# Routing plan: row offsets of the slot-tile schedule computed from list starts directly, with fewer dependent VectorE steps

A Trainium2 kernel in raw Bass, reviewed for correctness before it was run.

## The reference

~~~python
import numpy as np
import jax
import jax.numpy as jnp
def _softmax(x, axis=-1):
    return jax.nn.softmax(x, axis=axis)
def _gelu(x):
    return jax.nn.gelu(x, approximate=True)
def _silu(x):
    return jax.nn.silu(x)
def _sigmoid(x):
    return jax.nn.sigmoid(x)
def _layernorm(x, axis=-1, eps=1e-05):
    m = jnp.mean(x, axis=axis, keepdims=True)
    v = jnp.var(x, axis=axis, keepdims=True)
    return (x - m) / jnp.sqrt(v + eps)
def _scatter_add(tgt, idx, src, axis=0):
    return tgt.at[idx].add(src)
def _segment_sum(src, seg, n):
    return jax.ops.segment_sum(src, seg, n)
kernel_name = 'mk_conv_attn_hybrid_d2_conv_nchw512_r2_e72106'
def setup_inputs(seed: int=0):
    np.random.seed(seed)
    _w = jnp.asarray
    def _rec_inputs():
        import jax
        import jax.numpy as jnp
        _gk = jax.random.key(seed)
        x = 7.22e-05 + 1 * jax.random.normal(jax.random.fold_in(_gk, 1), (4, 256, 32, 32), jnp.float32)
        return x
    x = _rec_inputs()
    def _L0_conv_setup():
        import jax, jax.numpy as jnp
        import numpy as np
        B, C, H, W = (4, 256, 32, 32)
        C8 = C // 8
        key = jax.random.key(seed)
        ks = jax.random.split(key, 8)
        s = 0.02
        return {'x': jax.random.normal(ks[0], (B, C, H, W), dtype=jnp.float32), 'wq': jax.random.normal(ks[1], (C8, C), dtype=jnp.float32) * s, 'bq': jax.random.normal(ks[2], (C8,), dtype=jnp.float32) * s, 'wk': jax.random.normal(ks[3], (C8, C), dtype=jnp.float32) * s, 'bk': jax.random.normal(ks[4], (C8,), dtype=jnp.float32) * s, 'wv': jax.random.normal(ks[5], (C, C), dtype=jnp.float32) * s, 'bv': jax.random.normal(ks[6], (C,), dtype=jnp.float32) * s, 'gamma': jax.random.normal(ks[7], (1,), dtype=jnp.float32)}
    _L0_conv_all = _L0_conv_setup()
    _L0_conv_in = {k: v for k, v in _L0_conv_all.items() if k in ('wq', 'bq', 'wk', 'bk', 'wv', 'bv', 'gamma')}
    del _L0_conv_all
    def _L1_attn_setup():
        import jax, jax.numpy as jnp
        import numpy as np
        B, N, D_IN, D_OUT = (8, 1024, 256, 256)
        MEM_SIZE = 32
        def make_memory(num_steps, memory_size_internal):
            i = jnp.arange(num_steps)[:, None]
            j = jnp.arange(num_steps)[None, :]
            diff = i - j
            band = (diff > 0) & (diff <= memory_size_internal - 1)
            return jnp.where(band, diff, 0).astype(jnp.float32)
        key = jax.random.key(seed)
        k1, k2, k3, k4 = jax.random.split(key, 4)
        limit = float(np.sqrt(6.0 / (D_IN + D_OUT)))
        return {'input_data': jax.random.normal(k1, (B, N, D_IN), dtype=jnp.float32), 'W1': jax.random.uniform(k2, (D_IN, D_OUT), minval=-limit, maxval=limit, dtype=jnp.float32), 'W2': jax.random.uniform(k3, (D_IN, D_OUT), minval=-limit, maxval=limit, dtype=jnp.float32), 'bias': jax.random.normal(k4, (D_OUT,), dtype=jnp.float32)}
    _L1_attn_all = _L1_attn_setup()
    _L1_attn_in = {k: v for k, v in _L1_attn_all.items() if k in ('W1', 'W2', 'bias')}
    del _L1_attn_all
    def _L1_ffn_setup():
        import jax, jax.numpy as jnp
        import numpy as np
        TOP_K = 2
        key = jax.random.key(seed)
        k1, k2, k3, k4 = jax.random.split(key, 4)
        B, S, d = (4, 1024, 256)
        E, H = (32, 64)
        x = jax.random.normal(k1, (B, S, d), dtype=jnp.float32)
        expert_sel = jax.random.normal(k2, (E, d), dtype=jnp.float32) / np.sqrt(d).astype(np.float32)
        keys = jax.random.normal(k3, (E, d, H), dtype=jnp.float32) / np.sqrt(d).astype(np.float32)
        values = jax.random.normal(k4, (E, H, d), dtype=jnp.float32) / np.sqrt(E * H).astype(np.float32)
        return {'x': x, 'expert_sel': expert_sel, 'keys': keys, 'values': values}
    _L1_ffn_all = _L1_ffn_setup()
    _L1_ffn_in = {k: v for k, v in _L1_ffn_all.items() if k in ('expert_sel', 'keys', 'values')}
    del _L1_ffn_all
    return {'x': x, 'L0_conv_wq': _L0_conv_in['wq'], 'L0_conv_bq': _L0_conv_in['bq'], 'L0_conv_wk': _L0_conv_in['wk'], 'L0_conv_bk': _L0_conv_in['bk'], 'L0_conv_wv': _L0_conv_in['wv'], 'L0_conv_bv': _L0_conv_in['bv'], 'L0_conv_gamma': _L0_conv_in['gamma'], 'L1_attn_W1': _L1_attn_in['W1'], 'L1_attn_W2': _L1_attn_in['W2'], 'L1_attn_bias': _L1_attn_in['bias'], 'L1_ffn_expert_sel': _L1_ffn_in['expert_sel'], 'L1_ffn_keys': _L1_ffn_in['keys'], 'L1_ffn_values': _L1_ffn_in['values']}
def reference(x, L0_conv_wq, L0_conv_bq, L0_conv_wk, L0_conv_bk, L0_conv_wv, L0_conv_bv, L0_conv_gamma, L1_attn_W1, L1_attn_W2, L1_attn_bias, L1_ffn_expert_sel, L1_ffn_keys, L1_ffn_values):
    import jax
    import jax.numpy as jnp
    def _L0_conv_ref(x, wq, bq, wk, bk, wv, bv, gamma):
        import jax, jax.numpy as jnp
        import numpy as np
        B, C, H, W = (4, 256, 32, 32)
        C8 = C // 8
        b, c, h, w = x.shape
        q = jnp.einsum('bchw,oc->bohw', x, wq) + bq[None, :, None, None]
        k = jnp.einsum('bchw,oc->bohw', x, wk) + bk[None, :, None, None]
        v = jnp.einsum('bchw,oc->bohw', x, wv) + bv[None, :, None, None]
        qf = q.reshape(b, c // 8, h * w)
        kf = k.reshape(b, c // 8, h * w)
        energy = jnp.einsum('bci,bcj->bij', qf, kf).reshape(b, h, w, h, w)
        attn = jax.nn.softmax(energy, axis=-1)
        out = jnp.einsum('bchk,bhwkv->bcwv', v, attn)
        return gamma * out + x
    def _L1_attn_ref(input_data, W1, W2, bias):
        import jax, jax.numpy as jnp
        import numpy as np
        B, N, D_IN, D_OUT = (8, 1024, 256, 256)
        MEM_SIZE = 32
        def make_memory(num_steps, memory_size_internal):
            i = jnp.arange(num_steps)[:, None]
            j = jnp.arange(num_steps)[None, :]
            diff = i - j
            band = (diff > 0) & (diff <= memory_size_internal - 1)
            return jnp.where(band, diff, 0).astype(jnp.float32)
        num_steps = input_data.shape[1]
        memory = make_memory(num_steps, MEM_SIZE + 1)
        h_hatt = jnp.einsum('nm,bmd->bnd', memory, input_data)
        h = jnp.einsum('bnd,de->bne', input_data, W1)
        h = h + jnp.einsum('bnd,de->bne', h_hatt, W2) + bias
        return h
    def _L1_ffn_ref(x, expert_sel, keys, values):
        import jax, jax.numpy as jnp
        import numpy as np
        TOP_K = 2
        B, S, d = x.shape
        E = keys.shape[0]
        xt = x.reshape(-1, d)
        T = xt.shape[0]
        sel = jax.nn.sigmoid(xt @ expert_sel.T)
        sel_val, sel_idx = jax.lax.top_k(sel, TOP_K)
        w = jnp.zeros((T, E), dtype=xt.dtype).at[jnp.arange(T)[:, None], sel_idx].add(sel_val)
        h = jax.nn.relu(jnp.einsum('td,edh->teh', xt, keys))
        out = jnp.einsum('teh,te,ehv->tv', h, w, values)
        return out.reshape(B, S, -1)
    def _gn(v, G=32, eps=1e-05):
        B_, C_, H_, W_ = v.shape
        g = v.reshape(B_, G, C_ // G, H_, W_)
        m = jnp.mean(g, axis=(2, 3, 4), keepdims=True)
        s = jnp.var(g, axis=(2, 3, 4), keepdims=True)
        return ((g - m) / jnp.sqrt(s + eps)).reshape(v.shape)
    def _ln_c(v, eps=1e-06):
        m = jnp.mean(v, axis=1, keepdims=True)
        s = jnp.var(v, axis=1, keepdims=True)
        return (v - m) / jnp.sqrt(s + eps)
    def _ln_t(v, eps=1e-05):
        m = jnp.mean(v, axis=-1, keepdims=True)
        s = jnp.var(v, axis=-1, keepdims=True)
        return (v - m) / jnp.sqrt(s + eps)
    def _to_tokens(v):
        B_, C_, H_, W_ = v.shape
        return v.reshape(B_, C_, H_ * W_).transpose(0, 2, 1)
    def _from_tokens(t, like):
        B_, C_, H_, W_ = like.shape
        return t.transpose(0, 2, 1).reshape(B_, C_, H_, W_)
    x = _L0_conv_ref(x, L0_conv_wq, L0_conv_bq, L0_conv_wk, L0_conv_bk, L0_conv_wv, L0_conv_bv, L0_conv_gamma)
    t = _to_tokens(x)
    t = t + _L1_attn_ref(_ln_t(t), L1_attn_W1, L1_attn_W2, L1_attn_bias)
    t = t + _L1_ffn_ref(_ln_t(t), L1_ffn_expert_sel, L1_ffn_keys, L1_ffn_values)
    x = _from_tokens(t, x)
    return x
_drawn_inputs = setup_inputs
def setup_inputs(seed=0):
    import zlib
    import numpy as np
    out = dict(_drawn_inputs(seed))
    spreads = {}
    factors = {'L0_conv_wq': 6.889,
     'L0_conv_bq': 8.0,
     'L0_conv_wk': 6.755,
     'L0_conv_bk': 8.0,
     'L1_attn_W1': 6.166,
     'L1_attn_bias': 6.704,
     'L1_ffn_expert_sel': 8.0,
     'L1_ffn_keys': 8.0,
     'L1_ffn_values': 8.0}
    for name, (base, spread) in spreads.items():
        noise = np.random.default_rng([zlib.crc32(name.encode()), seed]).standard_normal(out[name].shape)
        drawn = base * np.exp(spread * noise) if base else spread * noise
        out[name] = jnp.asarray(drawn.astype(out[name].dtype))
    for name, factor in factors.items():
        out[name] = (out[name] * factor).astype(out[name].dtype)
    return out
~~~

## The kernel before

This version passed the check below.

Parts that the change does not touch are left out, as marked.

~~~python
import concourse.bass as bass
from concourse import mybir
from contextlib import ExitStack
F32 = mybir.dt.float32
F32R = mybir.dt.float32r
BF16 = mybir.dt.bfloat16
I32 = mybir.dt.int32
U32 = mybir.dt.uint32
ALU = mybir.AluOpType
ACT = mybir.ActivationFunctionType
AX = mybir.AxisListType
P = 128
B, C, H, W = 4, 256, 32, 32
HW = H * W
N = B * HW
TB = HW // P
NT = N // P
CH = C // P
QK = C // 8
WT = P // H
KB = W // WT
REACH = 32
NE, HID = 32, 64
CAP = N + P
ROW = C + 4
ID, WEIGHT, MEAN = C, C + 1, C + 2
HALF = P // 2
SLOT_TILES = (2 * N // HALF + NE) // 2
MIN_FULL = (2 * N - NE * (P - 1)) // P
GROUP = 4
NB = 4
XB = 8
EARLY = 3
FIRST_BY_SP = 2
SUMS = 4
SUM_ROWS = 8
TAIL_ROWS = 6
IN_PLACE = N - TAIL_ROWS * P
BLK = 8
LN_EPS = 1e-5
PB = NE * (HALF // BLK) // P
PR = NE * BLK // P
FILL_WARM = 6
DRAIN_WARM = 3
PLAN_WARM = 8
FIRST_WARM = 9
WARM = 14
PADROW = 2 * N
S_AV, S_TURN, S_MIX, S_NORM2, S_ROUTE, S_POS, S_SEND = 1, 2, 3, 4, 5, 6, 7
LAST = S_SEND
RB = 5
END_COPY = 6
LAST_FULL = 4
Q_STEP, K_STEP = 2, 3
def attention_moe(nc, x_cm, x_tok, wqk4, bqk4, wvT, bv, gamma, w1, w2, bias, selT, keys, values, out):
    slots_d = nc.dram_tensor("slot_rows", [NE * CAP + P, ROW], F32, kind="Internal").ap()
    with ExitStack() as ctx:
        def sb(name, shape, dt=F32):
            return ctx.enter_context(nc.sbuf_tensor(name, shape, dt))
        def ps(name, shape, dt=F32):
            return ctx.enter_context(nc.psum_tensor(name, shape, dt))
        def sem(name):
            return ctx.enter_context(nc.semaphore(name))
        wqk = sb("wqk", [P, CH, 5 * QK])
        bqk = sb("bqk", [4 * QK, 2])
        wv = sb("wv", [P, CH, C])
        gbv = sb("gbv", [P, C])
        gam = sb("gam", [P, 1])
        w12_hi = sb("w12_hi", [P, CH, 2, C], F32R)
        w12_lo = sb("w12_lo", [P, CH, 2, C], F32R)
        biasb = sb("biasb", [P, C])
        sels = sb("sels", [P, CH, NE])
        keys_s = sb("keys_s", [P, CH, NE, HID])
        values_s = sb("values_s", [P, NE, C])
        ident = sb("ident", [P, P])
        band = sb("band", [P, 2 * P])
        band_r = sb("band_r", [P, 2 * P], F32R)
        upper = sb("upper", [P, P], BF16)
        ones_b = sb("ones_b", [P, P], BF16)
        ones_f = sb("ones_f", [P, 3 * NE])
        warm = sb("warm", [P, 512], BF16)
        unused = sb("unused", [P, 1])
        iota_e = sb("iota_e", [P, 3, NE])
        lbase = sb("lbase", [P, 3, NE])
        ebase = lbase[:, 0, :]
        entry = sb("entry", [P, 2])
        out_ids = sb("out_ids", [P, NT, 2])
        pad_rows = sb("pad_rows", [P, BLK, ROW])
        half_neg = sb("half_neg", [P, 1])
        xc_or_xin = sb("xc_or_xin", [P, max(2 * CH * HW, NB * GROUP * ROW)])
        xc = xc_or_xin[:, 0:2 * CH * HW].rearrange("p (b a n) -> p b a n", b=2, a=CH)
        q_s = sb("q_s", [P, 2, TB, H])
        k_s = sb("k_s", [P, 2, WT, KB, W])
        k_once = sb("k_once", [P, KB * W])
        vT = sb("vT", [P, 2, KB, C])
        xt = sb("xt", [P, 4, C])
        prob = sb("prob", [P, 2, KB * WT, W])
        gmax = sb("gmax", [P, 2, WT * KB])
        gsum = sb("gsum", [P, 2, WT * KB])
        ginv = sb("ginv", [P, 2, WT * KB])
        t1 = sb("t1", [P, 3, C])
        t1b = sb("t1b", [P, 3, C])
        squares = sb("squares", [P, C])
        eps_col = sb("eps_col", [P, 1])
        mv1 = sb("mv1", [P, 2, 2])
        rstd1 = sb("rstd1", [P, 2, 3])
        u1 = sb("u1", [P, 2, C])
        uT_hi = sb("uT_hi", [P, 2, CH, P], F32R)
        uT_lo = sb("uT_lo", [P, 2, CH, P], F32R)
        z_hi = sb("z_hi", [P, 3, C], F32R)
        z_lo = sb("z_lo", [P, 3, C], F32R)
        z_end = sb("z_end", [P, 2, C], F32R)
        band_end = sb("band_end", [P, P], F32R)
        t2 = sb("t2", [P, NT, C])
        w12 = t2[:, NT - 2 * CH:].rearrange("p (s a) n -> p s a n", s=2)
        w12_as = t2[:, NT - 2 * CH:].rearrange("p (s a) n -> p a s n", s=2)
        mv2 = sb("mv2", [P, 2, 2])
        rstd2 = sb("rstd2", [P, 2, 3])
        rows = sb("rows", [P, RB, 2, ROW])
        u2T = sb("u2T", [P, 2, CH, P])
        ex = sb("ex", [P, 2, NE])
        ex1 = sb("ex1", [P, 2, NE])
        sig = sb("sig", [P, 2, NE])
        top = sb("top", [P, 4, 8])
        topi = sb("topi", [P, 2, 8], U32)
        hot = sb("hot", [P, 2, 2, NE])
        hotb = sb("hotb", [P, 2, NE], BF16)
        seen = sb("seen", [P, NE], BF16)
        spot = sb("spot", [P, 2, NE])
        picked = sb("picked", [P, 2, 2, NE])
        slot = sb("slot", [P, RB, 2], I32)
        full_i = sb("full_i", [P, NE], I32)
        lists = sb("lists", [P, 3, NE])
        rest = sb("rest", [P, NE])
        tiles_i = sb("tiles_i", [P, NE], I32)
        tiles_f = sb("tiles_f", [P, NE])
        plan_f = t1b.rearrange("p b n -> p (b n)")
        drow = plan_f[:, 0:3 * NE]
        plan_x = xt.rearrange("p b n -> p (b n)")
        tincl, texcl = (plan_x[:, (24 + 3 * i) * NE:(27 + 3 * i) * NE] for i in range(2))
        rowt = sb("rowt", [P, 3 * NE + 1])
        next_e = sb("next_e", [P, 3, NE])
        padr = sb("padr", [P, NE])
        blk_f = sb("blk_f", [P, NE])
        blk_i = sb("blk_i", [P, NE], I32)
        pick_b = sb("pick_b", [P, PB, NE])
        pick_r = sb("pick_r", [P, PR, NE])
        off_b = sb("off_b", [P, PB])
        off_r = sb("off_r", [P, PR])
        tmp_b = plan_x[:, 0:2 * PB * NE].rearrange("p (n c e) -> p n c e", n=2, c=PB)
        tmp_r = plan_x[:, 4 * NE:4 * NE + 2 * PR * NE].rearrange("p (n c e) -> p n c e", n=2, c=PR)
        ends = plan_x[:, 8 * NE:12 * NE].rearrange("p (n e) -> p n e", n=4)
        ebase_b = sb("ebase_b", [P, 2, NE])
        eoff_r = sb("eoff_r", [P, NE])
        pad_b = sb("pad_b", [P, 2, PB])
        pad_r = sb("pad_r", [P, 2, PR])
        over_b = sb("over_b", [P, PB])
        over_r = sb("over_r", [P, PR])
        pad_b_i = sb("pad_b_i", [P, PB], I32)
        pad_r_i = sb("pad_r_i", [P, PR], I32)
        sched = sb("sched", [P, 4])
        sums = sb("sums", [P, 2])
        at_row = sb("at_row", [P, 2])
        junk = plan_x[:, 12 * NE:24 * NE].rearrange("p (n c e) -> p n c e", n=2, c=2)
        sched_i = u1[0:4, 0, 0:P].bitcast(I32)
        xin = xc_or_xin[:, 0:NB * GROUP * ROW].rearrange("p (b k r) -> p b k r", b=NB, k=GROUP)
        far = 2 * GROUP * P // C
        xin_far = t2[:, far:].rearrange("p t n -> p (t n)")[:, 0:(XB - NB) * GROUP * ROW].rearrange(
            "p (b k r) -> p b k r", b=XB - NB, k=GROUP)
        dest = sb("dest", [P, 2 * NB, GROUP], I32)
        wgt = sb("wgt", [P, 2 * NB, GROUP])
        uT = prob.rearrange("p b j v -> p b (j v)").rearrange("p b (k a n) -> p b k a n", k=GROUP, a=CH)
        kk = k_s.rearrange("p b g j v -> p b (g j v)")
        kk_two = kk[:, :, 0:GROUP * CH * HID].rearrange("p b (w a n) -> p b w a n", w=GROUP // 2, a=CH)
        kk_half = kk.rearrange("p b (k a n) -> p b k a n", k=GROUP, a=CH)
        hT = q_s.rearrange("p b t h -> p (b t h)").rearrange("p (b k n) -> p b k n", b=2, k=GROUP // 2)
        vv = rows.rearrange("p t r n -> p (t r n)")[:, 0:4 * GROUP * C // 2].rearrange(
# ... lines 178 to 182 left out
        X = ps("X", [P, 2048])
        bank = [X[:, i * 512:(i + 1) * 512] for i in range(4)] + [ps(f"bank{i}", [P, 512])[:, :] for i in range(4, 8)]
        E = X.rearrange("p (w c) -> p w c", w=WT)[:, :, 0:KB * W]
# ... lines 186 to 241 left out
        GROUPS = SLOT_TILES // GROUP
        NO_PAD_GROUPS = MIN_FULL // GROUP
        WHOLE_GROUPS = (2 * N - NE * HALF) // P // GROUP
# ... lines 245 to 297 left out
        def _(sp):
# ... lines 299 to 347 left out
            sp.wait_ge(const_done, 1)
            sp.dma_start(slots_d[NE * CAP:NE * CAP + P, :], pad_rows[:, 0, :]).then_inc(spare_done, 16)
            sp.wait_ge(spare_done, 16)
            sp.wait_ge(sched_out, 1)
            starts = [sp.alloc_register(f"start{k}") for k in range(2 * GROUP)]
            def load_group(n):
                if n == 0:
                    start = loaded(sp, starts[:FIRST_BY_SP], entries(1, n)[:, 0:2 * FIRST_BY_SP:2], NE * CAP)
                    for i in range(RB):
                        sp.wait_ge(scattered[i], 2 * 16 * len(range(i, NT, RB)))
                elif parts(n) == 1:
                    start = loaded(sp, starts[:GROUP], entries(1, n)[:, ::2], NE * CAP)
                else:
                    start = loaded(sp, starts, entries(1, n), NE * CAP)
                if n == NB:
                    sp.wait_ge(u2_copied, NT)
                if n >= XB:
                    sp.wait_ge(cols_out, 2 * (n - XB) + 2)
                    sp.wait_ge(rebuilt, n - XB + 1)
                for k in range(GROUP if n > 0 else FIRST_BY_SP):
                    if parts(n) == 1:
                        sp.dma_start(row_buffer(n)[:, k, :], slots_d[bass.ds(start[k], P), :]).then_inc(ld_rows[n % XB], 16)
                    else:
                        for r in range(2):
                            sp.dma_start(row_buffer(n)[r * HALF:(r + 1) * HALF, k, :],
                                         slots_d[bass.ds(start[2 * k + r], HALF), :]).then_inc(ld_rows[n % XB], 16)
            for n in range(GROUPS):
                if n == NO_PAD_GROUPS:
                    sp.wait_ge(pads_done, 16 * (PB + PR))
                load_group(n)
            for i in range(NB):
                sp.wait_ge(y_sent[i], sent_before(GROUPS))
            sp.dma_start(tail[:, 0], tail_rows(0)).then_inc(ld_tail[0], 16)
            sp.wait_ge(tail_added, 1)
            sp.wait_ge(stored, 16 * SUMS)
            sp.dma_start(tail_rows(0)[:, tail_half(0)], tail[:, 0, tail_half(0)]).then_inc(tail_stored, 16)
            sp.wait_ge(tail_stored, 32)
        @block.gpsimd
        def _(pool):
            g = nc.gpsimd
            g.memset(ident[:, :], 0.0).then_inc(const_raw, 1)
            g.memset(upper[:, :], 1.0).then_inc(const_raw, 1)
            g.iota(band[:, :], pattern=[[1, 2 * P]], base=0, channel_multiplier=-1,
                   allow_small_or_imprecise_dtypes=True).then_inc(const_raw, 1)
            g.memset(pad_rows[:, :, :], 0.0).then_inc(const_raw, 1)
            g.memset(half_neg[:, :], -0.5)
            g.memset(eps_col[:, :], LN_EPS)
            g.memset(ones_b[:, :], 1.0)
            g.memset(ones_f[:, :], 1.0)
            g.memset(seen[:, :], 0.0)
            g.memset(rows[:, :, 1, MEAN:MEAN + 2], 0.0)
            g.iota(iota_e[:, :, :], pattern=[[0, 3], [1, NE]], base=0, channel_multiplier=0, allow_small_or_imprecise_dtypes=True)
            g.iota(ebase[:, :], pattern=[[CAP, NE]], base=0, channel_multiplier=0, allow_small_or_imprecise_dtypes=True)
            g.iota(entry[:, :], pattern=[[P, 2]], base=0, channel_multiplier=1, allow_small_or_imprecise_dtypes=True)
            g.iota(at_row[:, :], pattern=[[HALF * P, 2]], base=0, channel_multiplier=HALF, allow_small_or_imprecise_dtypes=True)
            g.memset(rowt[:, 3 * NE:3 * NE + 1], float(NE * CAP))
            g.memset(next_e[:, :, :], 1.0).then_inc(next_step, 1)
            pool.wait_ge(next_step, 1)
            g.memset(next_e[:, 0:2, NE - 1:NE], 1.0 - NE)
            g.memset(next_e[:, 2:3, NE - 1:NE], 0.0).then_inc(next_step, 1)
            for cols, pick, per in ((PB, pick_b, HALF // BLK), (PR, pick_r, BLK)):
                g.memset(pick[:, :, :], 1.0).then_inc(pick_step, 1)
            for n, (cols, pick, per) in enumerate(((PB, pick_b, HALF // BLK), (PR, pick_r, BLK))):
                pool.wait_ge(pick_step, 2 + 2 * n)
                g.affine_select(out=pick[:, :, :], in_=pick[:, :, :], compare_op=ALU.is_ge, fill=0.0, base=0,
                                pattern=[[P, cols], [-per, NE]], channel_multiplier=1).then_inc(pick_step, 1)
                pool.wait_ge(pick_step, 3 + 2 * n)
                g.affine_select(out=pick[:, :, :], in_=pick[:, :, :], compare_op=ALU.is_ge, fill=0.0, base=per - 1,
                                pattern=[[-P, cols], [per, NE]], channel_multiplier=-1).then_inc(pick_step, 1)
            g.iota(ebase_b[:, 0, :], pattern=[[CAP // BLK - HALF // BLK, NE]], base=0, channel_multiplier=0,
                   allow_small_or_imprecise_dtypes=True)
            g.iota(ebase_b[:, 1, :], pattern=[[CAP // BLK, NE]], base=0, channel_multiplier=0,
                   allow_small_or_imprecise_dtypes=True)
            g.iota(eoff_r[:, :], pattern=[[-BLK, NE]], base=0, channel_multiplier=0, allow_small_or_imprecise_dtypes=True)
            g.iota(off_b[:, :], pattern=[[P, PB]], base=0, channel_multiplier=1, allow_small_or_imprecise_dtypes=True)
            g.iota(off_r[:, :], pattern=[[P, PR]], base=0, channel_multiplier=1, allow_small_or_imprecise_dtypes=True)
            g.iota(out_ids[:, :, :], pattern=[[P, NT], [N, 2]], base=0, channel_multiplier=1,
                   allow_small_or_imprecise_dtypes=True).then_inc(const_raw, 1)
            pool.wait_ge(const_raw, 5)
            g.affine_select(out=ident[:, :], in_=ident[:, :], compare_op=ALU.not_equal, fill=1.0, base=0,
                            pattern=[[-1, P]], channel_multiplier=1).then_inc(const_raw, 1)
            g.affine_select(out=upper[:, :], in_=upper[:, :], compare_op=ALU.is_gt, fill=0.0, base=0,
                            pattern=[[1, P]], channel_multiplier=-1).then_inc(const_raw, 1)
            g.affine_select(out=band[:, :], in_=band[:, :], compare_op=ALU.is_gt, fill=0.0, base=0,
                            pattern=[[1, 2 * P]], channel_multiplier=-1).then_inc(const_raw, 1)
            g.iota(pad_rows[:, :, ID], pattern=[[1, BLK]], base=PADROW, channel_multiplier=BLK,
                   allow_small_or_imprecise_dtypes=True).then_inc(const_raw, 1)
            pool.wait_ge(const_raw, 9)
            g.affine_select(out=band[:, :], in_=band[:, :], compare_op=ALU.is_ge, fill=0.0, base=REACH,
                            pattern=[[-1, 2 * P]], channel_multiplier=1).then_inc(const_done, 1)
            def layer_norm_factors(t, mv_t, rstd, used, ve_done, rstd_done, nmr_done):
                pool.wait_ge(ve_done, t + 1)
# ... lines 440 to 442 left out
                g.tensor_scalar(rstd[:, t % 2, 2:3], mv_t[:, 0:1], rstd[:, t % 2, 1:2], -1.0 / C,
                                ALU.mult, ALU.mult).then_inc(nmr_done, 1)
            def scatter_rows(t, r):
                g.indirect_dma_start(
# ... lines 447 to 461 left out
            def scale_by_sums(t):
                pool.wait_ge(inv_done, t + 1)
                g.tensor_tensor(prob[:, t % 2], prob[:, t % 2],
                                ginv[:, t % 2].unsqueeze(2).to_broadcast([P, WT * KB, W]), ALU.mult).then_inc(prob_done, 1)
            def first_factors(t):
                layer_norm_factors(t, mv1[:, t % 2], rstd1, u1_done, ve1_done, rstd1_done, nmr1_done)
            def second_factors(t):
                layer_norm_factors(t, mv2[:, t % 2], rstd2, u2_copied, ve2_done, rstd2_done, nmr2_done)
            for s in range(NT):
# ... lines 471 to 479 left out
                if s == 0:
                    pool.wait_ge(w_hi_done, 1)
                    g.tensor_tensor(w12_lo[:, :, :, :], w12_as, w12_hi[:, :, :, :].bitcast(F32),
                                    ALU.subtract).then_inc(w_lo_done, 1)
            def first_row(t):
                rows_complete(t)
# ... lines 486 to 504 left out
            for r in range(2):
                g.memset(hT_half[r * HID:(r + 1) * HID, :, :, (1 - r) * HALF:(2 - r) * HALF], 0.0).then_inc(zeroed, 1)
            pool.wait_ge(padr_done, 2)
            blocks_d = slots_d.rearrange("(n k) c -> n (k c)", k=BLK)
            def fill_block(c):
                g.indirect_dma_start(
                    out=blocks_d, out_offset=bass.IndirectOffsetOnAxis(ap=pad_b_i[:, c:c + 1], axis=0),
                    in_=pad_rows[:, :, :].rearrange("p k c -> p (k c)"), in_offset=None,
                    bounds_check=NE * CAP // BLK - 1, oob_is_err=False).then_inc(pads_done, 16)
            def fill_row(c):
                g.indirect_dma_start(
                    out=slots_d, out_offset=bass.IndirectOffsetOnAxis(ap=pad_r_i[:, c:c + 1], axis=0),
                    in_=pad_rows[:, 0, :], in_offset=None,
                    bounds_check=NE * CAP - 1, oob_is_err=False).then_inc(pads_done, 16)
            for c in range(PR):
                fill_row(c)
# ... lines 521 to 540 left out
        def _(act):
# ... lines 542 to 559 left out
            def squared(x, mv_t, rstd_t, t, x_done, rstd_done, mv_done, ve_done):
                act.wait_ge(x_done, t + 1)
                after(act, ve_done, t)
                a.activation(squares[:, :], x, ACT.Square, bias=mv_t[:, 0:1], scale=-float(C),
                             accum_out=mv_t[:, 1:2]).then_inc(mv_done, 1)
                act.wait_ge(mv_done, t + 1)
# ... lines 566 to 709 left out
            first_starts = [act.alloc_register(f"first_start{k}") for k in range(FIRST_BY_SP, GROUP)]
            start = loaded(act, first_starts, entries(1, 0)[:, 2 * FIRST_BY_SP::2], NE * CAP)
            for i in range(RB):
                act.wait_ge(scattered[i], 2 * 16 * len(range(i, NT, RB)))
# ... lines 714 to 737 left out
        def _(dve):
# ... lines 739 to 744 left out
            def v_evac(b, j):
# ... lines 746 to 748 left out
                v.scalar_tensor_tensor(out=vT[:, b % 2, j, :], in0=src, scalar=gam[:, 0:1], in1=gbv[:, :],
                                       op0=ALU.mult, op1=ALU.add).then_inc(v_out, 1)
            v.memset(warm[:, :], 0.0).then_inc(warm_ready, 1)
            v.memset(z_end[2 * REACH:P, :, :].bitcast(F32), 0.0)
# ... lines 753 to 756 left out
            def z_low(t):
                dve.wait_ge(z_hi_done, t + 1)
                v.tensor_tensor(z_lo[:, t % 3], z_at(t), z_hi[:, t % 3].bitcast(F32), ALU.subtract).then_inc(z_lo_done, 1)
            def first_sum(t):
                dve.wait_ge(av_mm, t + 1)
# ... lines 762 to 764 left out
                after(dve, nmr1_done, t - 1)
                v.scalar_tensor_tensor(out=t1[:, t % 3], in0=av_p, scalar=1.0, in1=xt[:, t % 4], op0=ALU.mult, op1=ALU.add,
                                       accum_out=mv1[:, t % 2, 0:1]).then_inc(t1_done, 1)
            def turned_low(t):
                dve.wait_ge(uT_hi_done, t + 1)
                v.tensor_tensor(uT_lo[:, t % 2], uT_p, uT_hi[:, t % 2].bitcast(F32), ALU.subtract).then_inc(uT_lo_done, 1)
            def second_sum(t):
                dve.wait_ge(h_mm, t + 1)
                dve.wait_ge(t1b_done, t + 1)
                after(dve, mean_done, t - 1)
                v.scalar_tensor_tensor(out=t2[:, t], in0=h_at(t), scalar=1.0, in1=t1b[:, t % 3], op0=ALU.mult, op1=ALU.add,
                                       accum_out=mv2[:, t % 2, 0:1]).then_inc(t2_done, 1)
            def chosen(t):
# ... lines 778 to 784 left out
            def place(t):
                dve.wait_ge(pos_mm, t + 1)
                v.tensor_tensor(spot[:, t % 2], pos_at(), ebase[:, :], ALU.add).then_inc(spot_done, 1)
                if t < NT - 1:
                    v.tensor_tensor(seen[:, :], seen[:, :], hotb[:, t % 2], ALU.add).then_inc(seen_done, 1)
            def entry_rows(t):
                dve.wait_ge(spot_done, t + 1)
                v.tensor_tensor(picked[:, t % 2], hot[:, t % 2],
                                spot[:, t % 2].unsqueeze(1).to_broadcast([P, 2, NE]), ALU.mult).then_inc(picked_done, 1)
            def rows_of_slots(t):
                dve.wait_ge(picked_done, t + 1)
# ... lines 796 to 798 left out
            for s in range(NT):
# ... lines 800 to 809 left out
                v.tensor_tensor(prob[:, s % 2].rearrange("p (j w) v -> p w j v", w=WT), E.rearrange("p w (j v) -> p w j v", v=W),
                                gmax[:, s % 2].rearrange("p (w j) -> p w j", w=WT).unsqueeze(3)
                                .to_broadcast([P, WT, KB, W]), ALU.subtract).then_inc(centred, 1)
                if s == 0:
                    dve.wait_ge(ld_bcast, 48)
                    v.tensor_scalar(gbv[:, :], gbv[:, :], gam[:, 0:1], None, ALU.mult).then_inc(gbv_done, 1)
                    dve.wait_ge(gbv_done, 1)
                    for j in range(BEFORE_SUM):
# ... lines 818 to 909 left out
            place_rows(NT - 4)
            second_sum(NT - 1)
            plus_one(NT - 3)
            sigmoid(NT - 3)
            two_best(NT - 3)
            best_places(NT - 3)
            chosen(NT - 3)
            both_chosen(NT - 3)
            place_rows(NT - 3)
            plus_one(NT - 2)
            sigmoid(NT - 2)
            two_best(NT - 2)
            best_places(NT - 2)
            chosen(NT - 2)
            both_chosen(NT - 2)
            place_rows(NT - 2)
            plus_one(NT - 1)
            sigmoid(NT - 1)
            two_best(NT - 1)
            best_places(NT - 1)
            chosen(NT - 1)
            both_chosen(NT - 1)
            place_rows(NT - 1)
            dve.wait_ge(cnt_mm, 1)
            v.tensor_scalar(full_i[:, :], cnt_p, 1.0 / P, -(P - 1) / (2 * P), ALU.mult, ALU.add).then_inc(plan, 1)
            v.tensor_scalar(tiles_i[:, :], cnt_p, 1.0 / HALF, (HALF - 1) / (2 * HALF), ALU.mult, ALU.add).then_inc(plan, 1)
            dve.wait_ge(plan, 2)
            v.tensor_scalar(lists[:, 0, :], full_i[:, :], 2.0, None, ALU.mult).then_inc(plan, 1)
            v.tensor_copy(tiles_f[:, :], tiles_i[:, :]).then_inc(plan, 1)
            dve.wait_ge(plan, 4)
            v.tensor_tensor(rest[:, :], tiles_f[:, :], lists[:, 0, :], ALU.subtract).then_inc(plan, 1)
            for n in (1, 2):
                v.scalar_tensor_tensor(out=lbase[:, n, :], in0=lists[:, 0, :], scalar=float(HALF), in1=ebase[:, :],
                                       op0=ALU.mult, op1=ALU.add).then_inc(plan, 1)
            dve.wait_ge(plan, 7)
            v.tensor_scalar(lists[:, 2, :], rest[:, :], 1.0, None, ALU.is_equal).then_inc(plan, 1)
            dve.wait_ge(plan, 8)
            v.tensor_tensor(lists[:, 1, :], rest[:, :], lists[:, 2, :], ALU.subtract).then_inc(plan, 1)
            dve.wait_ge(plan, 9)
            v.tensor_tensor_scan(tincl[:, :], ones_f[:, :], lists[:, :, :].rearrange("p a e -> p (a e)"), 0.0,
                                 ALU.mult, ALU.add).then_inc(plan, 1)
            dve.wait_ge(plan, 10)
            v.tensor_tensor(texcl[:, :], tincl[:, :], lists[:, :, :].rearrange("p a e -> p (a e)"),
                            ALU.subtract).then_inc(plan, 1)
            dve.wait_ge(plan, 11)
            v.scalar_tensor_tensor(out=rowt[:, 0:3 * NE], in0=texcl[:, :], scalar=-float(HALF),
                                   in1=lbase[:, :, :].rearrange("p a e -> p (a e)"),
                                   op0=ALU.mult, op1=ALU.add).then_inc(plan, 1)
            dve.wait_ge(plan, 12)
            v.tensor_tensor(drow[:, :], rowt[:, 1:3 * NE + 1], rowt[:, 0:3 * NE], ALU.subtract).then_inc(plan, 1)
            dve.wait_ge(plan, 13)
            for c in range(2):
                v.scalar_tensor_tensor(out=junk[:, 1, c], in0=tincl, scalar=entry[:, c:c + 1], in1=drow[:, :],
                                       op0=ALU.is_le, op1=ALU.mult, accum_out=sums[:, c:c + 1]).then_inc(plan, 1)
            for c in range(2):
                v.scalar_tensor_tensor(out=junk[:, 0, c], in0=tincl, scalar=entry[:, c:c + 1],
                                       in1=next_e[:, :, :].rearrange("p a e -> p (a e)"),
                                       op0=ALU.is_le, op1=ALU.mult, accum_out=sched[:, c:c + 1]).then_inc(sched_done, 1)
            dve.wait_ge(plan, 15)
            for c in range(2):
                v.tensor_scalar(sched[:, 2 + c:3 + c], sums[:, c:c + 1], at_row[:, c:c + 1], float(NE * CAP),
                                ALU.add, ALU.min).then_inc(sched_done, 1)
            v.tensor_scalar(blk_i[:, :], cnt_p, 1.0 / BLK, (BLK - 1) / (2 * BLK), ALU.mult, ALU.add).then_inc(plan, 1)
            v.tensor_tensor(padr[:, :], cnt_p, ebase[:, :], ALU.add).then_inc(plan, 1)
            dve.wait_ge(plan, 17)
            v.tensor_copy(blk_f[:, :], blk_i[:, :]).then_inc(plan, 1)
            v.tensor_tensor(ends[:, 2, :], padr[:, :], eoff_r[:, :], ALU.add).then_inc(plan, 1)
            v.scalar_tensor_tensor(out=ends[:, 1, :], in0=tiles_f[:, :], scalar=float(HALF // BLK), in1=ebase_b[:, 1, :],
                                   op0=ALU.mult, op1=ALU.add).then_inc(plan, 1)
            dve.wait_ge(sched_mm, 1)
            v.tensor_copy(sched_i, sched_p).then_inc(sched_out, 1)
            dve.wait_ge(plan, 20)
            v.scalar_tensor_tensor(out=ends[:, 0, :], in0=ebase_b[:, 0, :], scalar=1.0, in1=blk_f[:, :],
                                   op0=ALU.mult, op1=ALU.add).then_inc(plan, 1)
            v.scalar_tensor_tensor(out=ends[:, 3, :], in0=blk_f[:, :], scalar=float(BLK), in1=ebase[:, :],
                                   op0=ALU.mult, op1=ALU.add).then_inc(plan, 1)
            dve.wait_ge(plan, 22)
            for n in range(2):
                v.tensor_tensor(tmp_b[:, n], pick_b[:, :, :], ends[:, n, :].unsqueeze(1).to_broadcast([P, PB, NE]),
                                ALU.mult).then_inc(plan, 1)
            for n in range(2):
                v.tensor_tensor(tmp_r[:, n], pick_r[:, :, :], ends[:, 2 + n, :].unsqueeze(1).to_broadcast([P, PR, NE]),
                                ALU.mult).then_inc(plan, 1)
            dve.wait_ge(plan, 26)
            v.tensor_reduce(pad_b[:, :, :], tmp_b[:, :, :, :], AX.X, ALU.add).then_inc(plan, 1)
            v.tensor_reduce(pad_r[:, :, :], tmp_r[:, :, :, :], AX.X, ALU.add).then_inc(plan, 1)
            dve.wait_ge(plan, 28)
            v.tensor_tensor(pad_b[:, 0, :], pad_b[:, 0, :], off_b[:, :], ALU.add).then_inc(plan, 1)
            v.tensor_tensor(pad_r[:, 0, :], pad_r[:, 0, :], off_r[:, :], ALU.add).then_inc(plan, 1)
            dve.wait_ge(plan, 30)
            v.tensor_tensor(over_b[:, :], pad_b[:, 0, :], pad_b[:, 1, :], ALU.is_ge).then_inc(plan, 1)
            v.tensor_tensor(over_r[:, :], pad_r[:, 0, :], pad_r[:, 1, :], ALU.is_ge).then_inc(plan, 1)
            dve.wait_ge(plan, 32)
            v.scalar_tensor_tensor(out=pad_b_i[:, :], in0=over_b[:, :], scalar=float(NE * CAP), in1=pad_b[:, 0, :],
                                   op0=ALU.mult, op1=ALU.add).then_inc(padr_done, 1)
            v.scalar_tensor_tensor(out=pad_r_i[:, :], in0=over_r[:, :], scalar=float(NE * CAP), in1=pad_r[:, 0, :],
                                   op0=ALU.mult, op1=ALU.add).then_inc(padr_done, 1)
            def hidden(n):
                dve.wait_ge(H_mm, n + 1)
                if n >= 2:
                    dve.wait_ge(Y_mm, n - 1)
                for r in range(2):
                    side = side_of(r)
                    if parts(n) == 1:
                        v.tensor_scalar(hT[side, n % 2], H_two[n % 2][side, :, r, :], 0.0, None, ALU.max).then_inc(hid_out, 1)
                    else:
                        tokens = slice(r * HALF, (r + 1) * HALF)
                        v.tensor_scalar(hT_half[side, n % 2, :, tokens], H_half[n % 2][side, :, tokens], 0.0, None,
                                        ALU.max).then_inc(hid_out, 1)
            def columns(n):
                dve.wait_ge(ld_rows[n % XB], rows_loaded(n))
                after(dve, y_sent[n % NB], sent_before(n - NB))
                v.tensor_copy(dest[:, n % (2 * NB), :], row_buffer(n)[:, :, ID]).then_inc(cols_out, 1)
                v.tensor_copy(wgt[:, n % (2 * NB), :], row_buffer(n)[:, :, WEIGHT]).then_inc(cols_out, 1)
            def weighted(n):
                dve.wait_ge(cols_out, 2 * n + 2)
                dve.wait_ge(rebuilt, n + 1)
                dve.wait_ge(Y_mm, n + 1)
                for k in range(GROUP):
                    v.scalar_tensor_tensor(out=yb[:, n % NB, k, :], in0=Y_p[n % 2][k % 2][:, k // 2, :],
                                           scalar=wgt[:, n % (2 * NB), k:k + 1], in1=yb[:, n % NB, k, :],
                                           op0=ALU.mult, op1=ALU.add).then_inc(y_out, 1)
            experts = [dve.alloc_register(f"values_expert{k}") for k in range(2 * GROUP)]
            def values_copied(n):
                expert = loaded(dve, experts, entries(0, n), NE - 1)
                if n >= 2:
                    dve.wait_ge(Y_mm, n - 1)
                for k in range(GROUP):
                    for r in range(parts(n)):
# ... lines 1039 to 1065 left out
        def _(pe):
# ... lines 1067 to 1103 left out
            for _ in range(FIRST_WARM):
                m.matmul(bank[7], warm[:, 0:P], warm[:, :], start=True, stop=True)
            pe.wait_ge(ld_wqk, 16)
            for c in range(2):
# ... lines 1108 to 1110 left out
            def energies(t):
# ... lines 1112 to 1119 left out
                for c in range(WT):
                    for g in range(WT):
                        at = slice(c * QK, (c + 1) * QK)
                        mm = m.matmul(E[g * H:(g + 1) * H, c, :], q_s[at, b % 2, tb, :],
                                      k_s[at, b % 2, g].rearrange("p j v -> p (j v)"), start=True, stop=True)
                mm.then_inc(e_mm, 1)
            pe.wait_ge(ld_wv, 16)
# ... lines 1127 to 1136 left out
            def positions(t):
# ... lines 1138 to 1140 left out
                pe.wait_ge(centred, min(t + S_POS + 1, NT))
                m.matmul(pos_at(), upper[:, :], hotb[:, t % 2], start=True, stop=False)
                m.matmul(pos_at(), ones_b[:, :], seen[:, :], start=False, stop=True).then_inc(pos_mm, 1)
                if t == NT - 1:
                    pe.wait_ge(t2_done, NT - 2)
                    m.matmul(cnt_p, ones_b[:, :], hotb[:, t % 2], start=True, stop=False)
                    m.matmul(cnt_p, ones_b[:, :], seen[:, :], start=False, stop=True).then_inc(cnt_mm, 1)
            def mix(t):
                pe.wait_ge(uT_lo_done, t + 1)
# ... lines 1150 to 1169 left out
            def memory(t):
# ... lines 1171 to 1179 left out
                for i, (b_, z) in enumerate(terms):
                    mm = m.matmul(h_at(t), b_, z, start=False, stop=(i == len(terms) - 1), skip_group_check=True)
                mm.then_inc(h_mm, 1)
            def logits(t):
# ... lines 1184 to 1203 left out
            for s in range(NT):
                if s > 2:
                    energies(s)
                if s == S_MIX:
                    pe.wait_ge(v_out, KB + 1)
                    for _ in range(FILL_WARM):
                        m.matmul(bank[4], warm[:, 0:P], warm[:, :], start=True, stop=True)
                for t in tiles(s, S_NORM2):
                    memory(t)
# ... lines 1213 to 1244 left out
            def kept_warm(n):
                pe.wait_ge(t1_done, NT)
                for _ in range(n):
                    m.matmul(bank[7], ones_b[:, :], warm[:, :], start=True, stop=True)
            attend(NT - 1)
            memory(NT - 4)
# ... lines 1251 to 1276 left out
            for _ in range(PLAN_WARM):
                m.matmul(bank[7], ones_b[:, :], warm[:, :], start=True, stop=True)
            pe.wait_ge(sched_done, 4)
            m.matmul(sched_p, sched[:, :], ident[:, :], start=True, stop=True).then_inc(sched_mm, 1)
            pe.wait_ge(sched_out, 1)
            pe.wait_ge(ld_keys, 48)
            for _ in range(WARM):
                m.matmul(bank[7], ones_b[:, :], warm[:, :], start=True, stop=True)
            def transposes(n):
                pe.wait_ge(ld_rows[n % XB], rows_loaded(n))
# ... lines 1287 to 1310 left out
            def outputs(n):
# ... lines 1312 to 1317 left out
                for k in range(GROUP):
                    h, w = ((hT[side_of(k), n % 2, k // 2], vv[side_of(k), n % 2, k // 2, 0, :]) if parts(n) == 1
                            else (hT_half[:, n % 2, k], vv_half[:, n % 2, k, :]))
                    mm = m.matmul(Y_p[n % 2][k % 2][:, k // 2, :], h, w, start=True, stop=True)
                mm.then_inc(Y_mm, 1)
            transposes(0)
# ... lines 1324 to 1335 left out
def kernel(**inputs):
# ... lines 1337 to 1341 left out
    laid = {
# ... lines 1343 to 1345 left out
        "bqk4": np.stack([np.tile(a["L0_conv_bk"], 4), np.tile(a["L0_conv_bq"], 4)], axis=1),
# ... lines 1347 to 1358 left out
    args = [nc.dram_tensor(k, v.shape, mybir.dt.from_np(v.dtype), kind="ExternalInput").ap() for k, v in laid.items()]
    args.append(nc.dram_tensor("out", [2 * N, C], F32, kind="ExternalOutput").ap())
# ... lines 1361 to 1365 left out
~~~

## The change

The plan that turns expert counts into starting rows for the slot tiles used to build exclusive prefix sums, then row bases, then their differences, as a serial chain. The new form takes differences of the list starts (`row_steps`) while `lists` is still being finished. It then forms `drow` as `lists * -HALF + row_steps`, so it no longer depends on the scan. `ebase` becomes its own tensor, `lbase` becomes a view of `list_rows` with the closing value `NE * CAP` in its last column, and the later `plan` waits move down by one.

~~~diff
--- before.py
+++ after.py
@@ -80,10 +80,11 @@
         ones_f = sb("ones_f", [P, 3 * NE])
         warm = sb("warm", [P, 512], BF16)
         unused = sb("unused", [P, 1])
         iota_e = sb("iota_e", [P, 3, NE])
-        lbase = sb("lbase", [P, 3, NE])
-        ebase = lbase[:, 0, :]
+        ebase = sb("ebase", [P, NE])
+        list_rows = sb("list_rows", [P, 3 * NE + 1])
+        lbase = list_rows[:, 0:3 * NE].rearrange("p (a e) -> p a e", a=3)
         entry = sb("entry", [P, 2])
         out_ids = sb("out_ids", [P, NT, 2])
         pad_rows = sb("pad_rows", [P, BLK, ROW])
         half_neg = sb("half_neg", [P, 1])
@@ -136,10 +137,9 @@
         tiles_f = sb("tiles_f", [P, NE])
         plan_f = t1b.rearrange("p b n -> p (b n)")
         drow = plan_f[:, 0:3 * NE]
         plan_x = xt.rearrange("p b n -> p (b n)")
-        tincl, texcl = (plan_x[:, (24 + 3 * i) * NE:(27 + 3 * i) * NE] for i in range(2))
-        rowt = sb("rowt", [P, 3 * NE + 1])
+        tincl, row_steps = (plan_x[:, (24 + 3 * i) * NE:(27 + 3 * i) * NE] for i in range(2))
         next_e = sb("next_e", [P, 3, NE])
         padr = sb("padr", [P, NE])
         blk_f = sb("blk_f", [P, NE])
         blk_i = sb("blk_i", [P, NE], I32)
@@ -397,11 +397,12 @@
             g.memset(seen[:, :], 0.0)
             g.memset(rows[:, :, 1, MEAN:MEAN + 2], 0.0)
             g.iota(iota_e[:, :, :], pattern=[[0, 3], [1, NE]], base=0, channel_multiplier=0, allow_small_or_imprecise_dtypes=True)
             g.iota(ebase[:, :], pattern=[[CAP, NE]], base=0, channel_multiplier=0, allow_small_or_imprecise_dtypes=True)
+            g.iota(lbase[:, 0, :], pattern=[[CAP, NE]], base=0, channel_multiplier=0, allow_small_or_imprecise_dtypes=True)
             g.iota(entry[:, :], pattern=[[P, 2]], base=0, channel_multiplier=1, allow_small_or_imprecise_dtypes=True)
             g.iota(at_row[:, :], pattern=[[HALF * P, 2]], base=0, channel_multiplier=HALF, allow_small_or_imprecise_dtypes=True)
-            g.memset(rowt[:, 3 * NE:3 * NE + 1], float(NE * CAP))
+            g.memset(list_rows[:, 3 * NE:3 * NE + 1], float(NE * CAP))
             g.memset(next_e[:, :, :], 1.0).then_inc(next_step, 1)
             pool.wait_ge(next_step, 1)
             g.memset(next_e[:, 0:2, NE - 1:NE], 1.0 - NE)
             g.memset(next_e[:, 2:3, NE - 1:NE], 0.0).then_inc(next_step, 1)
@@ -942,65 +943,60 @@
                 v.scalar_tensor_tensor(out=lbase[:, n, :], in0=lists[:, 0, :], scalar=float(HALF), in1=ebase[:, :],
                                        op0=ALU.mult, op1=ALU.add).then_inc(plan, 1)
             dve.wait_ge(plan, 7)
             v.tensor_scalar(lists[:, 2, :], rest[:, :], 1.0, None, ALU.is_equal).then_inc(plan, 1)
+            v.tensor_tensor(row_steps[:, :], list_rows[:, 1:3 * NE + 1], list_rows[:, 0:3 * NE],
+                            ALU.subtract).then_inc(plan, 1)
             dve.wait_ge(plan, 8)
             v.tensor_tensor(lists[:, 1, :], rest[:, :], lists[:, 2, :], ALU.subtract).then_inc(plan, 1)
-            dve.wait_ge(plan, 9)
+            dve.wait_ge(plan, 10)
             v.tensor_tensor_scan(tincl[:, :], ones_f[:, :], lists[:, :, :].rearrange("p a e -> p (a e)"), 0.0,
                                  ALU.mult, ALU.add).then_inc(plan, 1)
-            dve.wait_ge(plan, 10)
-            v.tensor_tensor(texcl[:, :], tincl[:, :], lists[:, :, :].rearrange("p a e -> p (a e)"),
-                            ALU.subtract).then_inc(plan, 1)
-            dve.wait_ge(plan, 11)
-            v.scalar_tensor_tensor(out=rowt[:, 0:3 * NE], in0=texcl[:, :], scalar=-float(HALF),
-                                   in1=lbase[:, :, :].rearrange("p a e -> p (a e)"),
-                                   op0=ALU.mult, op1=ALU.add).then_inc(plan, 1)
+            v.scalar_tensor_tensor(out=drow[:, :], in0=lists[:, :, :].rearrange("p a e -> p (a e)"), scalar=-float(HALF),
+                                   in1=row_steps[:, :], op0=ALU.mult, op1=ALU.add).then_inc(plan, 1)
             dve.wait_ge(plan, 12)
-            v.tensor_tensor(drow[:, :], rowt[:, 1:3 * NE + 1], rowt[:, 0:3 * NE], ALU.subtract).then_inc(plan, 1)
-            dve.wait_ge(plan, 13)
             for c in range(2):
                 v.scalar_tensor_tensor(out=junk[:, 1, c], in0=tincl, scalar=entry[:, c:c + 1], in1=drow[:, :],
                                        op0=ALU.is_le, op1=ALU.mult, accum_out=sums[:, c:c + 1]).then_inc(plan, 1)
             for c in range(2):
                 v.scalar_tensor_tensor(out=junk[:, 0, c], in0=tincl, scalar=entry[:, c:c + 1],
                                        in1=next_e[:, :, :].rearrange("p a e -> p (a e)"),
                                        op0=ALU.is_le, op1=ALU.mult, accum_out=sched[:, c:c + 1]).then_inc(sched_done, 1)
-            dve.wait_ge(plan, 15)
+            dve.wait_ge(plan, 14)
             for c in range(2):
                 v.tensor_scalar(sched[:, 2 + c:3 + c], sums[:, c:c + 1], at_row[:, c:c + 1], float(NE * CAP),
                                 ALU.add, ALU.min).then_inc(sched_done, 1)
             v.tensor_scalar(blk_i[:, :], cnt_p, 1.0 / BLK, (BLK - 1) / (2 * BLK), ALU.mult, ALU.add).then_inc(plan, 1)
             v.tensor_tensor(padr[:, :], cnt_p, ebase[:, :], ALU.add).then_inc(plan, 1)
-            dve.wait_ge(plan, 17)
+            dve.wait_ge(plan, 16)
             v.tensor_copy(blk_f[:, :], blk_i[:, :]).then_inc(plan, 1)
             v.tensor_tensor(ends[:, 2, :], padr[:, :], eoff_r[:, :], ALU.add).then_inc(plan, 1)
             v.scalar_tensor_tensor(out=ends[:, 1, :], in0=tiles_f[:, :], scalar=float(HALF // BLK), in1=ebase_b[:, 1, :],
                                    op0=ALU.mult, op1=ALU.add).then_inc(plan, 1)
             dve.wait_ge(sched_mm, 1)
             v.tensor_copy(sched_i, sched_p).then_inc(sched_out, 1)
-            dve.wait_ge(plan, 20)
+            dve.wait_ge(plan, 19)
             v.scalar_tensor_tensor(out=ends[:, 0, :], in0=ebase_b[:, 0, :], scalar=1.0, in1=blk_f[:, :],
                                    op0=ALU.mult, op1=ALU.add).then_inc(plan, 1)
             v.scalar_tensor_tensor(out=ends[:, 3, :], in0=blk_f[:, :], scalar=float(BLK), in1=ebase[:, :],
                                    op0=ALU.mult, op1=ALU.add).then_inc(plan, 1)
-            dve.wait_ge(plan, 22)
+            dve.wait_ge(plan, 21)
             for n in range(2):
                 v.tensor_tensor(tmp_b[:, n], pick_b[:, :, :], ends[:, n, :].unsqueeze(1).to_broadcast([P, PB, NE]),
                                 ALU.mult).then_inc(plan, 1)
             for n in range(2):
                 v.tensor_tensor(tmp_r[:, n], pick_r[:, :, :], ends[:, 2 + n, :].unsqueeze(1).to_broadcast([P, PR, NE]),
                                 ALU.mult).then_inc(plan, 1)
-            dve.wait_ge(plan, 26)
+            dve.wait_ge(plan, 25)
             v.tensor_reduce(pad_b[:, :, :], tmp_b[:, :, :, :], AX.X, ALU.add).then_inc(plan, 1)
             v.tensor_reduce(pad_r[:, :, :], tmp_r[:, :, :, :], AX.X, ALU.add).then_inc(plan, 1)
-            dve.wait_ge(plan, 28)
+            dve.wait_ge(plan, 27)
             v.tensor_tensor(pad_b[:, 0, :], pad_b[:, 0, :], off_b[:, :], ALU.add).then_inc(plan, 1)
             v.tensor_tensor(pad_r[:, 0, :], pad_r[:, 0, :], off_r[:, :], ALU.add).then_inc(plan, 1)
-            dve.wait_ge(plan, 30)
+            dve.wait_ge(plan, 29)
             v.tensor_tensor(over_b[:, :], pad_b[:, 0, :], pad_b[:, 1, :], ALU.is_ge).then_inc(plan, 1)
             v.tensor_tensor(over_r[:, :], pad_r[:, 0, :], pad_r[:, 1, :], ALU.is_ge).then_inc(plan, 1)
-            dve.wait_ge(plan, 32)
+            dve.wait_ge(plan, 31)
             v.scalar_tensor_tensor(out=pad_b_i[:, :], in0=over_b[:, :], scalar=float(NE * CAP), in1=pad_b[:, 0, :],
                                    op0=ALU.mult, op1=ALU.add).then_inc(padr_done, 1)
             v.scalar_tensor_tensor(out=pad_r_i[:, :], in0=over_r[:, :], scalar=float(NE * CAP), in1=pad_r[:, 0, :],
                                    op0=ALU.mult, op1=ALU.add).then_inc(padr_done, 1)
~~~

## The check

The check is the build for the chip, then a run in the instruction-level simulator with its race detector on. The run must end, and the outputs must be finite and agree with the reference within bounds. The ways it can end:

A. it passes
B. a data race: two accesses to the same memory (SBUF, PSUM or DRAM) that nothing orders, a PSUM bank conflict among them
C. a semaphore race: a wait that different increments can meet, or an increment or clear that is not ordered with a wait and can change what the wait sees
D. deadlock or hang: instructions wait on each other for ever, whether the build finds the cycle, the simulator stops, or the run times out
E. NaN or inf turns up in an output or on the way
F. wrong values: finite, but they differ from the reference by more than the check allows
G. a read of memory that was never written or still holds another tile's data, or an access out of bounds
H. the build refuses the kernel: no space, an operand or instruction that the hardware rules do not allow, or a check of the builder such as low-precision accumulation
I. the chip stops the program with an error

## The review, before the run

**Algebra, the riskiest part.** Before, `rowt[i] = lbase[i] - 64*texcl[i]` and `drow[i] = rowt[i+1] - rowt[i]`. For i < 95 this equals `lbase[i+1] - lbase[i] - 64*lists[i]`, which is exactly the new expression.

Index 95 differs. The old value was `NE*CAP - lbase[95] + 64*texcl[95]`. The new one is `NE*CAP - lbase[95] - 64*lists[95]`, which is lower by 64 times the total count T.

- That element enters `sums` only where `tincl[95] <= entry`, which means entry e >= T.
- There the sum telescopes to `NE*CAP - 64*T`, since `lbase[0]` is 0 for expert 0.
- `at_row` is 64*e (`HALF * P` per column, `HALF` per partition), so the result is `NE*CAP + 64*(e - T)`, at least 135168.
- `ALU.min` with `float(NE * CAP)` returns 135168, as before.

For e < T the counted prefix gives `lbase[i] - 64*texcl[i]`, as before. All values are integers far below 2^24, so fp32 is exact.

**`plan` counts.**
- `full_i`, `tiles_i` reach 2; `lists[0]`, `tiles_f` reach 4; `rest` and two `lbase` writes reach 7.
- `lists[2]` is 8, `row_steps` 9, `lists[1]` 10, the scan 11, `drow` 12.
- The two `sums` are 13 and 14; `blk_i`, `padr` 15 and 16; `blk_f`, `ends[2]`, `ends[1]` 17 to 19; `ends[0]`, `ends[3]` 20 and 21.
- Four products reach 25, two reductions 27, two offsets 29, two comparisons 31.

The waits 7, 8, 10, 12, 14, 16, 19, 21, 25, 27, 29, 31 each match. None exceeds what has been issued, so nothing shown can hang.

**The partial wait.** `dve.wait_ge(plan, 8)` now stands after nine increments have been issued. Both increments 8 and 9 come from VectorE's one in-order queue, so 8 means `lists[2]` is complete. That is all the `lists[1]` subtraction needs, and `row_steps` in flight touches neither `rest` nor `lists`.

**RAW on the new tensors.** `row_steps` reads all 97 columns of `list_rows`. Columns 0 to 31 come from the new GpSimd iota, 32 to 95 from VectorE (6 and 7, covered by `wait_ge(plan, 7)`), and 96 from the GpSimd memset. `drow` reads all of `lists` and `row_steps` after `wait_ge(plan, 10)`. The accumulations read `tincl` and `drow` after `wait_ge(plan, 12)`.

**GpSimd to VectorE.** The new iota sits between the `ebase` iota and the closing-column memset. In the old kernel VectorE already read results of both neighbours under the same ordering. Later GpSimd work ending in `const_done` follows all three, so the new write is covered alike. No byte of `list_rows` is left unwritten.

**Reused memory.** `row_steps` takes the old `texcl` columns 864 to 959 of `plan_x`, inside `xt[:, 3]`. `tincl` is at 768 to 863, `junk` at 384 to 767, `ends` at 256 to 383, and the two temporaries below 256, so nothing overlaps. The write moves from step 11 to step 9. The visible reader of that `xt` buffer, `first_sum(31)`, is on VectorE and long past. `tincl` already overwrote the same `xt` buffer with no extra cross-engine wait. `drow` stays in `t1b[:, 0]`, still after `second_sum(NT - 1)`.

**Shapes and build.** Both `row_steps` inputs are [128, 96] fp32 from partition 0. `lbase[:, 0, :]` matches the one-dimensional iota pattern. SBUF use falls by 64 floats per partition. No visible use of `rowt` or `texcl` remains.

**PSUM.** `cnt_p` is still read by `blk_i` and `padr` after the `sched` writes and before `sched_out`, so PE's order against it is unchanged.

**Least trust.** A wait on `plan` by another engine in the omitted lines is the weakest point. A wait for 32 would hang, because the total is now 31. Waits from 12 to 31 would only be met by a later operation than before. Every use shown is on VectorE, and GpSimd waits on `padr_done` instead.

A 93%, B 2%, C 1%, D 1%, E 0.3%, F 1.5%, G 0.5%, H 0.5%, I 0.2%
Forecast: A

## The result

The version passed the check. It also gave the right result on a Trainium2 chip.

## Which parts matter

Each of these was run through the same check:

- the change without its part at lines 968 to 974 (from `dve.wait_ge(plan, 15)`) of the kernel before: deadlocked ("DeadlockException: Deadlock detected! / simulate(): machine quiescent with 21 timeline(s) still parked — deadlock: /   core 0 I-10366: parked on DeviceAcquire { device: Engine { engine: PE, component: WAIT_STAGE }, role: OTHER, parts: DeviceParts { mask: 65535, mode: 0 } }")
- the change without its part at lines 986 to 1002 (from `dve.wait_ge(plan, 22)`) of the kernel before: deadlocked ("DeadlockException: Deadlock detected! / simulate(): machine quiescent with 17 timeline(s) still parked — deadlock: /   core 0 I-10410: parked on SemWait { wait: SyncWait { sync_type: semaphore, id: 206, ant_name: Some("hid_out"), wait_mode: sem_ge_imm, wait_value: Some(2), wait_reg: None }, receive_overhead_ns: 12 }")

## Why

The change passed, so the points below explain why it holds. Two runs with a part left out settle the semaphore counting in two places. The rest follows from the code and from the pass of the whole.

**The count of `plan`.** The old chain of `texcl`, `rowt` and `drow` gave three increments. The new code gives two, from `row_steps` and the new `drow`. Every later `plan` total therefore drops by one.

Up to the two `sums` accumulations there are now 14 increments, so `dve.wait_ge(plan, 14)` can be met. `blk_i` and `padr` bring 16, the next three operations 19, `ends[0]` and `ends[3]` 21. The products, reductions, offsets and comparisons then reach 25, 27, 29 and 31.

**First run with a part left out (lines 968 to 974).** `dve.wait_ge(plan, 15)` stays, as does the 17 behind it. In VectorE's program 14 increments precede the wait for 15, and the 15th is on `blk_i`, which follows it. VectorE therefore waits for its own later instruction.

The two `sched[:, 2 + c:3 + c]` writes also follow, so `sched_done` stays at 2. PE's `pe.wait_ge(sched_done, 4)` cannot then be met. The run deadlocked, and its message names a PE timeline.

**Second run with a part left out (lines 986 to 1002).** `dve.wait_ge(plan, 22)` stays, as do the old values of the four `plan` waits after it. The wait for 22 has 21 increments before it, and the 22nd is on the first `tmp_b` product after it. `sched_out` has already been given by then, so other engines get further.

The message shows a timeline waiting for `hid_out` at 2. `hidden(n)`, the visible giver of `hid_out`, comes after the stuck wait in VectorE's program. The line of that `hid_out` wait is left out above.

**The wait of 8 behind nine increments.** `lists[2]` gives 8 and `row_steps` gives 9, both from VectorE in program order. The Trainium skill's PSUM page calls that queue strict FIFO, so 8 is taken to mean that `lists[2]` is complete, and the race detector accepted the wait. The `lists[1]` subtraction needs no more than that.

The scan and `drow` read all of `lists` and so need the tenth increment, from `lists[1]`. `dve.wait_ge(plan, 10)` gives it. Had the old 9 stayed there, both could have read `lists[1]` before it was complete (not run).

**The values.** For every index below 95, `lbase[i+1] - lbase[i] - 64*lists[i]` equals the old difference. At index 95 the new value is smaller by 64 times the total T.

That element enters `sums` only for entries e of at least T. There the sum is `NE*CAP - 64*T`, and `at_row` adds 64*e. The result is never below `NE*CAP` = 135168, and `ALU.min` brings it back to that value. Without the `min`, entries past T would point beyond that value (not run).

**The new tensors.** `list_rows` is written whole: columns 0 to 31 by the new iota, 32 to 95 by the two `lbase` operations (increments 6 and 7), and 96 by the memset. `row_steps` reads it after `dve.wait_ge(plan, 7)`. Without the new iota, columns 0 to 31 would be a read of unwritten memory (not run).

`row_steps` occupies columns 864 to 959 of `plan_x`, next to `tincl` at 768 to 863 and clear of `junk`, which ends at 767.

**Not settled.** No run shown isolates index 95, the new iota, the shift from 9 to 10 or from 20 to 19. Whether another engine waits on `plan` cannot be read where lines are left out; the pass shows only that nothing hung or went wrong.

## On a chip

The version also gave the right result on a Trainium2 chip, so little is left open. The Trainium skill's page on VectorE perf modes says that a VectorE result read by the next VectorE instruction without a semaphore can be stale, and the `plan` waits guard against this.

## The review in hindsight

The review was right, and the deciding step was the running count of `plan`: each wait was set against the increments issued before it in VectorE's program ("None exceeds what has been issued, so nothing shown can hang"). The two runs with a part left out confirm that this was the place to count. In each run the first wait left back asked for exactly one increment more than had been issued.

The review also worked out the one index where the algebra differs. It carried the difference through `at_row` to the `ALU.min`, which is what makes the shorter formula equivalent. It looked at the wait for 8 separately, though nine increments are already issued there, and tied it to the operand that needs it.

Its least trusted place, a `plan` wait in lines left out, could not be closed from the lines shown. The passing run shows that no such wait hangs. One small gap remains: a wait for 9, 10 or 11 in a left-out line would now be met by an earlier operation than before (`row_steps` in place of `lists[1]`, `lists[1]` in place of the scan, the scan in place of `texcl`), and the review spoke only of 12 and up.

## What to carry to other kernels

When an edit removes one increment from a counted semaphore, recount every later wait on it, on every engine, to the end of the program. In both runs a wait left one too high stopped VectorE, and the part of the message printed above does not show that wait.

When two steps are reordered under one counter, check which increment each wait value now stands for and whether its reader needs that one. When a formula is simplified by telescoping, work the last element by hand and follow the difference to the line that absorbs it.
